# A change to a kernel

A Trainium2 kernel in raw Bass. Each change is traced through the code before it is run; then its result is given, and at the end why.

## The inputs

From the reference program:

~~~python
kernel_name = 'mk_xattn_ffn_d1_seqx_r4_4b1ec3'
~~~

The reference program's inputs, by name, type and shape:

~~~text
x: float32 [4, 512, 512]
ctx_512: float32 [4, 512, 128]
L0_xattn_Wq: float32 [128, 128]
L0_xattn_Wk: float32 [128, 128]
L0_xattn_gamma_raw: float32 []
L0_ffn_gate_w: float32 [8, 512]
L0_ffn_w1: float32 [8, 512, 352]
L0_ffn_w3: float32 [8, 512, 352]
L0_ffn_w2: float32 [8, 352, 512]
L0_ffn_sw1: float32 [512, 704]
L0_ffn_sw3: float32 [512, 704]
L0_ffn_sw2: float32 [704, 512]
~~~

## The kernel

This version passes the check below. Parts that the changes do not touch are left out, as marked.

~~~python
from contextlib import ExitStack
import concourse.bass as bass
from concourse import mybir
ALU = mybir.AluOpType
ACT = mybir.ActivationFunctionType
F32 = mybir.dt.float32
BF16 = mybir.dt.bfloat16
F16 = mybir.dt.float16
I32 = mybir.dt.int32
AX = mybir.AxisListType
RMAX = bass.bass_isa.ReduceOp.max
RADD = bass.bass_isa.ReduceOp.add
P = 128
B, N, DM = 4, 512, 512
DC = 128
HEADS, DH = 4, 32
TOPK_KEEP = int(N * 0.3)
NT = N // P
KC = DM // P
TT = B * NT
E, FI = 8, 352
FS = 2 * FI
SC = -(-FS // P)
FC = -(-FI // P)
SLOTS = 2
PAIRS = TT * P * SLOTS
ET = (PAIRS + E * (P - 1)) // P
HALVINGS = 12
BITS = 24
RANKS = 8
LN_EPS = 1e-5
SIM_SCALE = 1.0 / (float(DH) ** 0.5 * HEADS)
def landed(j, par):
    return 8 * (j + 2 - par)
def chunk_rows(width, c):
    return min(P, width - c * P)
def build(nc, x, ctxt, wq, wk, gamma, gate_w, w1, w3, w2, sw1, sw3, sw2, out, z_dram, res_dram, y_dram):
    with ExitStack() as stack:
        def sb(name, shape, dt=F32):
            return stack.enter_context(nc.sbuf_tensor(name, shape, dt))
        def sem(name):
            return stack.enter_context(nc.semaphore(name))
# ... lines 43 to 46 left out
        w13_in = w13_sb[:].rearrange("p (g k i) -> p g k i", g=2 * E + 1, k=KC)
# ... lines 48 to 51 left out
        def over_w2(at, width):
            return w2_sb[:, at:at + width]
        x1 = [over_w2(i * NT * DM, NT * DM).rearrange("p (t n) -> p t n", t=NT) for i in range(2)]
# ... lines 55 to 58 left out
        def in_room(at, width):
            return room[:, at:at + width]
        S = in_room(0, NT * N).rearrange("p (t n) -> p t n", t=NT)
        A = in_room(NT * N, NT * N).rearrange("p (t n) -> p t n", t=NT)
# ... lines 63 to 86 left out
        ssil = over_w2(4 * NT * DM + SC * N, N)
        junk = sb("junk", [P, 2, N], mybir.dt.uint8)
        gam = sb("gam", [P, 4])
        pows = sb("pows", [P, BITS + 1])
        wtab = sb("wtab", [P, BITS + 1])
        big = sb("big", [P, 1])
        tD = sb("tD", [P, NT])
        cnt = sb("cnt", [P, NT])
        okc = sb("okc", [P, NT])
        thr = sb("thr", [P, NT])
        top8 = sb("top8", [P, NT, RANKS])
        oh8 = sb("oh8", [P, NT, RANKS])
        missed = sb("missed", [P, 2])
        redo = sb("redo", [1, 1], I32)
        st1 = sb("st1", [P, NT, 6])
        mv1 = sb("mv1", [P, NT, 2])
        mv2 = sb("mv2", [P, NT, 2])
        sc1 = sb("sc1", [P, 3, NT])
        sc2 = sb("sc2", [P, 3, NT])
        mhalf = sb("mhalf", [P, NT])
        lg = sb("lg", [P, TT, E])
        ps = stack.enter_context(nc.psum_tensor("ps", [P, 8, 512], F32))
        def bank(i):
            return ps[:, i, :]
        sems = {}
        def sm(name):
            if name not in sems:
                sems[name] = sem(name)
            return sems[name]
# ... lines 116 to 138 left out
        INV_T = 2
        HG0 = 4
        EZ, EH, EHT, EY = 0, 1, 5, 6
        def store_res(sp, b):
            sp.wait_ge(sm("y_added"), NT * (b + 1))
            sp.dma_start(res_dram[b * N:(b + 1) * N].rearrange("(t p) n -> p t n", p=P), x1[b % 2]).then_inc(sm("res_out"), 16)
        @block.sync
        def _(sp):
            sp.dma_start(wqk[:, 0, :], wq[:]).then_inc(sm("wq_in"), 16)
            sp.dma_start(wqk[:, 1, :], wk[:]).then_inc(sm("wq_in"), 16)
            sp.dma_start(gw_in, gate_w[:]).then_inc(sm("wq_in"), 16)
            sp.dma_start(gam[:, 0:1], gamma[:].broadcast_to([P, 1])).then_inc(sm("gamma_in"), 16)
            def load_batch(b):
                if b == 0:
                    sp.dma_start(c_in, ctxt[b].rearrange("(t p) d -> p t d", p=P)).then_inc(sm(f"ctx_in{b % 2}"), 16)
                if b >= 2:
                    sp.wait_ge(sm("res_out"), 16 * (b - 1))
                sp.dma_start(x1[b % 2], x[b].rearrange("(t p) n -> p t n", p=P)).then_inc(sm(f"x_in{b % 2}"), 16)
            load_batch(0)
            sp.dma_start(sw13_in[:, 0], sw1.rearrange("(k p) i -> p k i", p=P)).then_inc(sm("sw13_in"), 16)
# ... lines 159 to 165 left out
            sp.wait_ge(sm("sw_high"), 2)
            for g in range(2 * E):
                src = (w1, w3)[g // E][g % E]
                sp.dma_start(w13_in[:, g + 1], src.rearrange("(k p) i -> p k i", p=P)).then_inc(sm(f"w13_in{g % 4}"), 16)
            for b in range(B):
                sp.wait_ge(sm("z_done"), NT * (b + 1))
                sp.dma_start(z_dram[b * N:(b + 1) * N].rearrange("(t p) n -> p t n", p=P), z).then_inc(sm("z_out"), 16)
                if b >= 1:
                    store_res(sp, b - 1)
# ... lines 175 to 177 left out
            sp.wait_ge(sm("res_out"), 16 * B)
            sp.wait_ge(sm("z_out"), 16 * B)
            sp.wait_ge(sm("tokid_made"), 1)
            fullf = FI // P
# ... lines 182 to 184 left out
            def store_y(j, par):
                sp.wait_ge(sm("y_done"), j + 1)
                sp.dma_start(y_dram[bass.ds(j, 1)].rearrange("a p n -> (a p) n"), ysb[par]).then_inc(sm(f"y_out{par}"), 16)
            for j in range(5):
                store_y(j, j % 2)
# ... lines 190 to 201 left out
        def _(gp):
            made = [0]
            def const(ins):
                ins.then_inc(consts, 1)
                made[0] += 1
                gp.wait_ge(consts, made[0])
            const(gp.memset(ones, 1.0))
            const(gp.memset(mhalf[:], -0.5))
            const(gp.memset(half[:], 0.5))
            for i in range(BITS + 1):
                const(gp.memset(pows[:, i:i + 1], 2.0 ** -i))
            const(gp.affine_select(out=ident[:], in_=ones, compare_op=ALU.is_equal, fill=0.0, base=0,
                                   pattern=[[-1, P]], channel_multiplier=1))
            gp.sem_inc(sm("ident_made"), 1)
            const(gp.affine_select(out=tri, in_=ones, compare_op=ALU.is_gt, fill=0.0, base=0,
                                   pattern=[[1, P]], channel_multiplier=-1))
            const(gp.iota(iota_q, pattern=[[1, P]], base=0, channel_multiplier=0, allow_small_or_imprecise_dtypes=True))
# ... lines 219 to 221 left out
            gp.sem_inc(sm("consts_made"), 1)
            step = sm("pool_step")
            steps = [0]
            def link(ins):
                ins.then_inc(step, 1)
                steps[0] += 1
                gp.wait_ge(step, steps[0])
            def norm(which):
                gp.wait_ge(sm("squares_summed"), which + 1)
                link(gp.partition_all_reduce(wnorm[:, which, 1:2], wnorm[:, which, 0:1], P, RADD))
                gp.tensor_tensor(wnorm[:, which, 2:3], wnorm[:, which, 1:2], half[:], ALU.pow).then_inc(sm("wnorm_made"), 1)
            def blend(b):
                gp.wait_ge(sm("stats1"), NT * (b + 1))
                gp.wait_ge(sm("gamma_made"), 1)
                link(gp.tensor_scalar(sc1[:, 0, :], mv1[:, :, 1], LN_EPS, None, ALU.add))
                link(gp.tensor_tensor(sc1[:, 1, :], sc1[:, 0, :], mhalf[:], ALU.pow))
                link(gp.tensor_scalar(sc1[:, 0, :], sc1[:, 1, :], gam[:, 2:3], None, ALU.mult))
                link(gp.tensor_tensor(sc1[:, 1, :], sc1[:, 0, :], mv1[:, :, 0], ALU.mult))
                link(gp.tensor_scalar(sc1[:, 2, :], sc1[:, 1, :], -1.0, None, ALU.mult))
                link(gp.tensor_scalar(sc1[:, 0, :], sc1[:, 0, :], 1.0, None, ALU.add))
                for t in range(NT):
                    gp.tensor_scalar(x1[b % 2][:, t, :], x1[b % 2][:, t, :], sc1[:, 0, t:t + 1], sc1[:, 2, t:t + 1],
                                     ALU.mult, ALU.add).then_inc(sm("blended"), 1)
            def normed(b):
                gp.wait_ge(sm("stats2"), NT * (b + 1))
                link(gp.tensor_scalar(sc2[:, 0, :], mv2[:, :, 1], LN_EPS, None, ALU.add))
                link(gp.tensor_tensor(sc2[:, 1, :], sc2[:, 0, :], mhalf[:], ALU.pow))
                link(gp.tensor_tensor(sc2[:, 0, :], sc2[:, 1, :], mv2[:, :, 0], ALU.mult))
                link(gp.tensor_scalar(sc2[:, 2, :], sc2[:, 0, :], -1.0, None, ALU.mult))
                for t in range(NT):
                    gp.tensor_scalar(z[:, t, :], x1[b % 2][:, t, :], sc2[:, 1, t:t + 1], sc2[:, 2, t:t + 1],
                                     ALU.mult, ALU.add).then_inc(sm("z_done"), 1)
            def find_missed(b):
                gp.wait_ge(sm("missed_set"), b + 1)
                gp.partition_all_reduce(missed[:, 1:2], missed[:, 0:1], P, RMAX).then_inc(sm("missed_any"), 1)
            for b in range(B):
                blend(b)
                if b == 0:
                    norm(0)
                find_missed(b)
                normed(b)
                if b == 1:
                    norm(1)
            gp.wait_ge(sm("z_out"), 16 * B)
            gp.wait_ge(sm("tokid_made"), 1)
            gp.wait_ge(sm("attn_idle"), 1)
            def gather(j, par, first):
                if not first:
                    gp.wait_ge(sm(f"gathered{par}"), landed(j - 2, par))
                    gp.sem_inc(sm("pool_pass"), 1)
                gp.tensor_copy(gidx[par][:], tokid[:, bass.ds(j, 1)]).then_inc(sm("gidx_made"), 1)
                if not first:
                    gp.wait_ge(sm("zg_turned"), j - 1)
                    gp.sem_inc(sm("pool_pass"), 1)
                gp.wait_ge(sm("gidx_made"), j + 1)
                gp.sem_inc(sm("pool_pass"), 1)
                gp.indirect_dma_start(out=zg[par], out_offset=None, in_=z_dram[:],
                                      in_offset=bass.IndirectOffsetOnAxis(ap=gidx[par][:], axis=0)).then_inc(sm(f"gathered{par}"), 16)
            for j in range(3):
                gather(j, j % 2, j < 2)
# ... lines 282 to 287 left out
            for t in range(TT):
                for s, row in ((0, row0), (1, row1)):
                    gp.indirect_dma_start(out=row[:, t, :], out_offset=None, in_=y_dram.rearrange("j p n -> (j p) n"),
                                          in_offset=bass.IndirectOffsetOnAxis(ap=posi[:, s, t:t + 1], axis=0)).then_inc(sm(f"rows_in{t}"), 16)
        ACT_TILES = {True: 2, False: 2}
        def split_tiles(b):
            n = ACT_TILES[b == 0]
            return list(range(NT - n)), list(range(NT - n, NT))
        AT_STEP = [3, 3, 3, 3]
        STEPS = SC + NT
        def squares_at(b, s):
            n = 2 * (b * STEPS + s - 5)
            return [g for g in (n, n + 1) if 0 <= g < 2 * E]
        def split_at(b, s):
            g = b * STEPS + s - STEPS - 7
            return [g] if 0 <= g < 2 * E else []
        def halving_range(s):
            return range(sum(AT_STEP[:s]), sum(AT_STEP[:s + 1])) if s < len(AT_STEP) else []
        def counted(b, i):
            before = sum(len(split_tiles(c)[1]) for c in range(b)) * HALVINGS
            return before + (i + 1) * len(split_tiles(b)[1])
        @block.scalar
        def _(act):
            act.wait_ge(sm("gamma_in"), 16)
            act.activation(gam[:, 1:2], gam[:, 0:1], ACT.Tanh, scale=0.5).then_inc(sm("gamma_tanh"), 1)
            act.wait_ge(sm("w_psum"), 1)
            act.copy(wT[:], ps[:, 0, 0:2 * DC].rearrange("p (a d) -> p a d", a=2)).then_inc(sm("w_ev"), 1)
            act.copy(gwT[:], ps[:, 1, 0:KC * E].rearrange("p (k e) -> p k e", e=E)).then_inc(sm("w_ev"), 1)
            def project(b):
                act.wait_ge(sm("ctx_turned"), b + 1)
                if b:
                    act.wait_ge(sm("qk_made"), 2 * b)
                act.copy(cT, bank(0)).then_inc(sm("cT_done"), 1)
                act.wait_ge(sm("qk_made"), 2 * b + 1)
                if b:
                    act.wait_ge(sm("sim_made"), NT * b)
                act.copy(qT, bank(1)).then_inc(sm("qk_done"), 1)
                act.wait_ge(sm("qk_made"), 2 * b + 2)
                act.copy(kT, bank(2)).then_inc(sm("qk_done"), 1)
                for t in range(NT):
                    act.wait_ge(sm("sim_made"), NT * b + t + 1)
                    if b:
                        act.wait_ge(sm("masked"), NT * b)
                    act.activation(S[:, t, :], bank((t + 3) % 4), ACT.Identity, scale=SIM_SCALE).then_inc(sm("sim_done"), 1)
                if b + 1 < B:
                    act.dma_start(c_in, ctxt[b + 1].rearrange("(t p) d -> p t d", p=P)).then_inc(sm(f"ctx_in{(b + 1) % 2}"), 16)
            def lift(b):
                act.wait_ge(sm("tA_set"), HALVINGS * b + 1)
                if b:
                    act.wait_ge(sm("z_out"), 16 * b)
                    act.wait_ge(sm("z_turned"), KC * b)
                for t in range(NT):
                    act.activation(A[:, t, :], S[:, t, :], ACT.Identity, bias=wtab[:, 0:1]).then_inc(sm("lifted"), 1)
            def tanh(b):
                for t in range(NT):
                    act.wait_ge(sm("top_done"), NT * b + t + 1)
                    act.activation(A[:, t, :], S[:, t, :], ACT.Tanh, scale=0.5).then_inc(sm("tanh_done"), 1)
            def count(b, i):
                act.wait_ge(sm("tA_set"), HALVINGS * b + i + 1)
                for t in split_tiles(b)[1]:
                    act.activation(bank(t), S[:, t, :], ACT.Sign, bias=tD[:, t:t + 1], scale=-1.0,
                                   accum_out=cnt[:, t:t + 1]).then_inc(sm("counted"), 1)
            def turn_z(b):
                for k in range(KC):
                    act.wait_ge(sm("z_turned"), KC * b + k + 1)
                    if b >= 2:
                        act.wait_ge(sm("s_up"), SC * (b - 1))
                    act.copy(zT[b % 2][:, 0, k, :], bank(k)).then_inc(sm("zT_high"), 1)
            def square_shared():
                act.wait_ge(sm("sw13_in"), 32)
                for a in range(2):
                    act.activation(w13_sb[:, (2 + a) * KC * FS:(3 + a) * KC * FS], w13_sb[:, a * KC * FS:(a + 1) * KC * FS], ACT.Square,
                                   accum_out=wsq[:, a:a + 1]).then_inc(sm("squared"), 1)
                act.activation(w13_sb[:, 4 * KC * FS:4 * KC * FS + KC * E], gwT[:].rearrange("p k e -> p (k e)"), ACT.Square,
                               accum_out=wsq[:, 2:3]).then_inc(sm("squared"), 1)
            def square_expert(g):
                act.wait_ge(sm(f"w13_in{g % 4}"), 16 * (g // 4 + 1))
                if g:
                    act.wait_ge(sm("squared"), 3 + g)
                act.activation(w13_in[:, 0], w13_in[:, g + 1], ACT.Square, accum_out=wsq[:, 3 + g:4 + g]).then_inc(sm("squared"), 1)
            def high_shared():
                act.wait_ge(sm("scaled"), 1)
                for a in range(2):
                    act.activation(sw13_v[:, a, :, 0, :], sw13_in[:, a], ACT.Identity, scale=scl[:, 0, 0:1]).then_inc(sm("sw_high"), 1)
                act.activation(gw16[:, :, 0, :], gwT[:], ACT.Identity, scale=scl[:, 0, 0:1]).then_inc(sm("sw_high"), 1)
            def high_expert(g):
                act.wait_ge(sm("scaled"), 2)
                if g:
                    act.wait_ge(sm("w_low"), g)
                act.activation(w13_v[:, g, :, 0, :], w13_in[:, g + 1], ACT.Identity, scale=scl[:, 1, 0:1]).then_inc(sm("w_high"), 1)
            def silu(b, c):
                m = chunk_rows(FS, c)
                g = SC * b + c
                act.wait_ge(sm("s_up"), g + 1)
                if g >= 1:
                    act.wait_ge(sm("hg_done"), g)
                act.activation(ssil[0:m], bank(HG0 + 2 * (c % 2))[0:m], ACT.Silu, scale=scl[0:m, 0, 1:2]).then_inc(sm("silu_done"), 1)
            project(0)
            for i in range(HALVINGS):
                count(0, i)
                if i == 0:
                    lift(0)
                if i == HALVINGS // 2:
                    square_shared()
            high_shared()
            tanh(0)
            turn_z(0)
            for b in range(B):
                if b + 1 < B:
                    project(b + 1)
                for s in range(SC + NT):
# ... lines 399 to 404 left out
                    if b + 1 < B:
                        for i in halving_range(s):
                            count(b + 1, i)
                            if i == 0:
                                lift(b + 1)
                        if s == 5:
                            tanh(b + 1)
                    elif s == 0:
# ... lines 413 to 416 left out
            def silu_e(j, par):
                act.wait_ge(sm("e_up"), j + 1)
                act.activation(esil[par], bank(EH + 2 * par)[:, 0:FI], ACT.Silu, scale=scl[:, 1, 1:2]).then_inc(sm("e_silu"), 1)
            def zg_ev(j, par):
                act.wait_ge(sm("zg_turned"), j + 1)
                act.copy(zgT[par][:, 0], bank(EZ).rearrange("p (k n) -> p k n", k=KC)).then_inc(sm("zgT_high"), 1)
            def hgT_ev(j, par):
                act.wait_ge(sm("e_hturned"), j + 1)
                act.copy(hgT[par][:, 0:FC - 1, :], bank(EHT)[:, 0:(FC - 1) * P].rearrange("p (c n) -> p c n", n=P)).then_inc(sm("hgT_done"), 1)
                last = chunk_rows(FI, FC - 1)
                act.copy(hgT[par][0:last, FC - 1, :], bank(EHT)[0:last, (FC - 1) * P:FC * P]).then_inc(sm("hgT_done"), 1)
            def e_step(s, par, lo=True):
                if not isinstance(s, int) or s < ET:
                    if not isinstance(s, int) or s >= 2:
# ... lines 431 to 449 left out
        def _(dve):
            step = sm("dve_step")
            steps = [0]
            def link(ins):
                ins.then_inc(step, 1)
                steps[0] += 1
                dve.wait_ge(step, steps[0])
            def follow(ins):
                ins.then_inc(step, 1)
                steps[0] += 1
            def settle():
                dve.wait_ge(step, steps[0])
            dve.wait_ge(sm("gamma_tanh"), 1)
            link(dve.tensor_scalar(gam[:, 2:3], gam[:, 1:2], -0.5, 0.5, ALU.mult, ALU.add))
            dve.tensor_scalar(gam[:, 3:4], gam[:, 1:2], 0.125, 0.125, ALU.mult, ALU.add).then_inc(sm("gamma_made"), 1)
            def stats1(b):
                dve.wait_ge(sm(f"x_in{b % 2}"), 16 * (b // 2 + 1))
                for t in range(NT):
                    link(dve.bn_stats(st1[:, t, :], x1[b % 2][:, t, :]))
                    dve.bn_aggr(mv1[:, t, :], st1[:, t, :]).then_inc(sm("stats1"), 1)
            def open_range(b):
                dve.wait_ge(sm("sim_done"), NT * (b + 1))
                dve.wait_ge(sm("consts_made"), 1)
                link(dve.tensor_reduce(big[:], S, AX.XY, ALU.max, apply_absolute_value=True))
                link(dve.tensor_scalar(big[:].bitcast(I32), big[:].bitcast(I32), 0x7F800000, None, ALU.bitwise_and))
                link(dve.tensor_scalar(wtab[:], pows[:], big[:, 0:1], 2.0, ALU.mult, ALU.mult))
                dve.memset(tD[:], 0.0).then_inc(sm("t_zero"), 1)
                dve.wait_ge(sm("t_zero"), b + 1)
                dve.sem_inc(sm("tA_set"), 1)
            def halve(b, i):
                dt, at = split_tiles(b)
                for t in dt:
                    follow(dve.tensor_scalar(junk[:, t, :], S[:, t, :], tD[:, t:t + 1], None, ALU.is_ge, ALU.add,
                                             accum_out=cnt[:, t:t + 1]))
                settle()
                d = slice(dt[0], dt[-1] + 1)
                a = slice(at[0], at[-1] + 1)
                link(dve.tensor_scalar(okc[:, d], cnt[:, d], float(TOPK_KEEP), -0.5, ALU.is_ge, ALU.add))
                link(dve.scalar_tensor_tensor(tD[:, d], okc[:, d], wtab[:, i:i + 1], tD[:, d], ALU.mult, ALU.add))
                dve.wait_ge(sm("counted"), counted(b, i))
                link(dve.tensor_scalar(okc[:, a], cnt[:, a], float(N - 2 * TOPK_KEEP), -0.5, ALU.is_le, ALU.add))
                ins = dve.scalar_tensor_tensor(tD[:, a], okc[:, a], wtab[:, i:i + 1], tD[:, a], ALU.mult, ALU.add)
                if i + 1 < HALVINGS:
                    ins.then_inc(sm("tA_set"), 1)
                else:
                    link(ins)
            def pick(b):
                link(dve.tensor_scalar(thr[:], tD[:], wtab[:, HALVINGS:HALVINGS + 1], None, ALU.add))
                for t in range(NT):
                    follow(dve.tensor_scalar(bank(t), S[:, t, :], thr[:, t:t + 1], None, ALU.is_lt, ALU.add,
                                             accum_out=cnt[:, t:t + 1]))
                settle()
                for t in range(NT):
                    dve.wait_ge(sm("lifted"), NT * b + t + 1)
                    follow(dve.tensor_tensor(A[:, t, :], bank(t), A[:, t, :], ALU.mult))
                settle()
                for t in range(NT):
                    dve.max(top8[:, t, :], A[:, t, :]).then_inc(sm("top_done"), 1)
                link(dve.tensor_scalar(okc[:], cnt[:], float(TOPK_KEEP - N - 1), None, ALU.add))
                link(dve.tensor_tensor(oh8[:], iota_e[:].unsqueeze(1).broadcast_to([P, NT, RANKS]),
                                       okc[:].unsqueeze(2).broadcast_to([P, NT, RANKS]), ALU.is_equal))
                link(dve.tensor_reduce(missed[:, 0:1], oh8[:], AX.XY, ALU.add))
                dve.tensor_scalar(missed[:, 0:1], missed[:, 0:1], float(NT), None, ALU.is_lt).then_inc(sm("missed_set"), 1)
                dve.wait_ge(sm("top_done"), NT * (b + 1))
                link(dve.tensor_tensor(oh8[:], oh8[:], top8[:], ALU.mult))
                link(dve.tensor_reduce(thr[:], oh8[:], AX.X, ALU.add))
                link(dve.tensor_scalar(thr[:], thr[:], wtab[:, 0:1], wtab[:, BITS:BITS + 1], ALU.subtract, ALU.subtract))
                dve.wait_ge(sm("missed_any"), b + 1)
                link(dve.tensor_copy(redo[:], missed[0:1, 1:2]))
                any_missed = dve.value_load(redo[0:1, 0:1], min_val=0, max_val=1)
                per = NT + 2
                base = (per * (BITS - HALVINGS) + 1) * b
                with dve.If(any_missed > 0):
                    with dve.Fori(HALVINGS, BITS) as i:
                        for t in range(NT):
                            dve.tensor_scalar(bank(t), S[:, t, :], tD[:, t:t + 1], None, ALU.is_ge, ALU.add,
                                              accum_out=cnt[:, t:t + 1]).then_inc(sm("redone"), 1)
                        dve.wait_ge(sm("redone"), base + NT + (i - HALVINGS) * per)
                        dve.tensor_scalar(okc[:], cnt[:], float(TOPK_KEEP), -0.5, ALU.is_ge, ALU.add).then_inc(sm("redone"), 1)
                        dve.wait_ge(sm("redone"), base + NT + 1 + (i - HALVINGS) * per)
                        dve.scalar_tensor_tensor(tD[:], okc[:], wtab[:, bass.ds(i, 1)], tD[:], ALU.mult, ALU.add).then_inc(sm("redone"), 1)
                        dve.wait_ge(sm("redone"), base + NT + 2 + (i - HALVINGS) * per)
                        dve.sem_inc(sm("dve_pass"), 1)
                    dve.tensor_scalar(thr[:], tD[:], wtab[:, BITS:BITS + 1], None, ALU.subtract).then_inc(sm("redone"), 1)
                    dve.wait_ge(sm("redone"), base + per * (BITS - HALVINGS) + 1)
                    dve.sem_inc(sm("dve_pass"), 1)
                with dve.Else():
                    dve.sem_inc(sm("redone"), per * (BITS - HALVINGS) + 1)
            def mask(b):
                for t in range(NT):
                    follow(dve.tensor_scalar(bank(t), S[:, t, :], thr[:, t:t + 1], None, ALU.is_ge))
                settle()
                for t in range(NT):
                    dve.wait_ge(sm("tanh_done"), NT * b + t + 1)
                    dve.scalar_tensor_tensor(A[:, t, :], A[:, t, :], 1.0, bank(t), ALU.add, ALU.mult).then_inc(sm("masked"), 1)
                dve.wait_ge(sm("masked"), NT * (b + 1))
                for t in range(NT):
                    dve.wait_ge(sm("blended"), NT * b + t + 1)
                    follow(dve.scalar_tensor_tensor(x1[b % 2][:, t, :], A[:, t, :], gam[:, 3:4], x1[b % 2][:, t, :], ALU.mult, ALU.add))
                settle()
            def join(b):
                for t in range(NT):
                    dve.wait_ge(sm("a_turned"), NT * b + t + 1)
                    dve.scalar_tensor_tensor(x1[b % 2][:, t, :], bank(t), gam[:, 3:4], x1[b % 2][:, t, :], ALU.mult, ALU.add).then_inc(sm("joined"), 1)
                for t in range(NT):
                    dve.wait_ge(sm("joined"), NT * b + t + 1)
                    link(dve.bn_stats(st1[:, t, :], x1[b % 2][:, t, :]))
                    dve.bn_aggr(mv2[:, t, :], st1[:, t, :]).then_inc(sm("stats2"), 1)
            def sum_squares(which):
                parts = wsq[:, 3:3 + 2 * E] if which else wsq[:, 0:3]
                dve.wait_ge(sm("squared"), (0, 3)[which] + parts.shape[1])
                dve.tensor_reduce(wnorm[:, which, 0:1], parts, AX.X, ALU.add).then_inc(sm("squares_summed"), 1)
            def scale(which):
                top = wnorm[:, which, 2:3]
                to, back = scl[:, which, 0:1], scl[:, which, 1:2]
                dve.wait_ge(sm("wnorm_made"), which + 1)
                link(dve.tensor_scalar(top.bitcast(I32), top.bitcast(I32), 0x7F800000, None, ALU.bitwise_and))
                link(dve.tensor_scalar(top, top, 2.0 ** -60, None, ALU.max))
                link(dve.reciprocal(to, top))
                link(dve.tensor_scalar(back, top, 2.0 ** -14, None, ALU.mult))
                dve.tensor_scalar(to, to, 2.0 ** 14, None, ALU.mult).then_inc(sm("scaled"), 1)
                dve.wait_ge(sm("scaled"), which + 1)
            def low_shared():
                for a in range(2):
                    dve.wait_ge(sm("sw_high"), a + 1)
                    dve.scalar_tensor_tensor(sw13_v[:, a, :, 1, :], sw13_in[:, a], scl[:, 0, 0:1], sw13_v[:, a, :, 0, :],
                                             ALU.mult, ALU.subtract).then_inc(sm("sw_low"), 1)
                dve.wait_ge(sm("sw_high"), 3)
                dve.scalar_tensor_tensor(gw16[:, :, 1, :], gwT[:], scl[:, 0, 0:1], gw16[:, :, 0, :],
                                         ALU.mult, ALU.subtract).then_inc(sm("sw_low"), 1)
            def low_expert(g):
                dve.wait_ge(sm("w_high"), g + 1)
                dve.scalar_tensor_tensor(w13_v[:, g, :, 1, :], w13_in[:, g + 1], scl[:, 1, 0:1], w13_v[:, g, :, 0, :],
                                         ALU.mult, ALU.subtract).then_inc(sm("w_low"), 1)
            def low_z(b):
                for k in range(KC):
                    dve.wait_ge(sm("zT_high"), KC * b + k + 1)
                    dve.tensor_tensor(zT[b % 2][:, 1, k, :], bank(k), zT[b % 2][:, 0, k, :], ALU.subtract).then_inc(sm("zT_done"), 1)
            def logits(b):
                dve.wait_ge(sm("lg_made"), b + 1)
                dve.tensor_scalar(lg[:, b * NT:(b + 1) * NT, :], bank(0)[:, 0:NT * E].rearrange("p (t e) -> p t e", e=E),
                                  scl[:, 0, 1:2], None, ALU.mult).then_inc(sm("lg_done"), 1)
            def hidden(b, c):
                m = chunk_rows(FS, c)
                dve.wait_ge(sm("silu_done"), SC * b + c + 1)
                if b:
                    dve.wait_ge(sm("s_down"), NT * b)
                dve.scalar_tensor_tensor(hgs[0:m, c, :], bank(HG0 + 2 * (c % 2) + 1)[0:m], scl[0:m, 0, 1:2], ssil[0:m],
                                         ALU.mult, ALU.mult).then_inc(sm("hg_done"), 1)
            def add_y(b, t):
                dve.wait_ge(sm("s_down"), NT * b + t + 1)
                dve.wait_ge(sm("z_done"), NT * (b + 1))
                dve.tensor_tensor(x1[b % 2][:, t, :], bank(HG0 + t), x1[b % 2][:, t, :], ALU.add).then_inc(sm("y_added"), 1)
            def v(i):
                return rt[:, i, :].rearrange("p (t e) -> p t e", e=E)
            def over_e(ap):
                return ap.unsqueeze(2).broadcast_to([P, TT, E])
            def over_t(ap, n=TT):
                return ap.unsqueeze(1).broadcast_to([P, n, E])
            W0, W1, POS0, POS1, Q0, J0 = 0, 1, 2, 3, 4, 6
            def route_a():
                dve.wait_ge(sm("lg_done"), B)
                link(dve.tensor_reduce(r16[:, 8, :], lg[:], AX.X, ALU.max))
                dve.tensor_tensor(v(0), lg[:], over_e(r16[:, 8, :]), ALU.subtract).then_inc(sm("lg_shifted"), 1)
            def first_of(prob, best, oh, tmp):
                link(dve.tensor_tensor(v(tmp), v(prob), over_e(best), ALU.is_equal))
                link(dve.tensor_scalar(v(tmp), v(tmp), -float(E), float(E), ALU.mult, ALU.add))
                link(dve.tensor_tensor(v(tmp), v(tmp), over_t(iota_e[:]), ALU.add))
                link(dve.tensor_reduce(r16[:, 9, :], v(tmp), AX.X, ALU.min))
                link(dve.tensor_tensor(v(oh), over_t(iota_e[:]), over_e(r16[:, 9, :]), ALU.is_equal))
# ... lines 620 to 635 left out
            def route_c():
                dve.wait_ge(sm("ranked"), 1)
                T = v(1)
# ... lines 639 to 676 left out
            def invert(c):
                s, t = c // TT, c % TT
                if c >= 2:
                    dve.wait_ge(sm("inv_used"), c - 1)
                else:
                    dve.wait_ge(sm("etab_made"), 1)
                dve.tensor_scalar(qoh[c % 2], iota_q, r16[:, Q0 + s, t:t + 1], None, ALU.is_equal).then_inc(sm("inv_made"), 1)
                dve.tensor_scalar(joh[c % 2], iota_j, r16[:, J0 + s, t:t + 1], tok[:, t:t + 1], ALU.is_equal, ALU.mult).then_inc(sm("inv_made"), 1)
            stats1(0)
            open_range(0)
            for i in range(HALVINGS):
                halve(0, i)
            sum_squares(0)
            scale(0)
            low_shared()
            pick(0)
            mask(0)
            join(0)
            low_z(0)
            logits(0)
            for b in range(B):
                if b + 1 < B:
                    stats1(b + 1)
                    open_range(b + 1)
                for s in range(SC + NT):
                    if s < SC:
                        hidden(b, s)
# ... lines 704 to 711 left out
                    if b + 1 < B:
                        for i in halving_range(s):
                            halve(b + 1, i)
                        if s == 4:
                            pick(b + 1)
                        if s == 5:
                            mask(b + 1)
                        if s == 7:
                            join(b + 1)
                    else:
                        if s == 0:
# ... lines 723 to 735 left out
            def low_row(j, par):
                dve.wait_ge(sm("zgT_high"), j + 1)
                dve.tensor_tensor(zgT[par][:, 1], bank(EZ).rearrange("p (k n) -> p k n", k=KC), zgT[par][:, 0],
                                  ALU.subtract).then_inc(sm("zgT_done"), 1)
            low_row(0, 0)
            def e_step(s, par):
# ... lines 742 to 769 left out
        def _(pe):
# ... lines 771 to 779 left out
            def similar(b):
# ... lines 781 to 788 left out
                for a in range(2):
                    pe.matmul(bank(1 + a), wT[:, a, :], cT, start=True, stop=True).then_inc(sm("qk_made"), 1)
                pe.wait_ge(sm("qk_done"), 2 * (b + 1))
                for t in range(NT):
                    pe.matmul(bank((t + 3) % 4), qT[:, t * P:(t + 1) * P], kT, start=True, stop=True).then_inc(sm("sim_made"), 1)
            def turn_a(b):
                pe.wait_ge(sm("masked"), NT * (b + 1))
                for t in range(NT):
                    for j in range(NT):
                        ins = pe.transpose(bank(t)[:, j * P:(j + 1) * P], A[:, j, t * P:(t + 1) * P], ident[:])
                    ins.then_inc(sm("a_turned"), 1)
            def turn_z(b):
                pe.wait_ge(sm("z_done"), NT * (b + 1))
                for k in range(KC):
                    for t in range(NT):
                        ins = pe.transpose(bank(k)[:, t * P:(t + 1) * P], z[:, t, k * P:(k + 1) * P], ident[:])
                    ins.then_inc(sm("z_turned"), 1)
                pe.wait_ge(sm("zT_done"), KC * (b + 1))
                for t in range(NT):
# ... lines 808 to 824 left out
            def shared_down(b, t):
                pe.wait_ge(sm("hg_done"), SC * (b + 1))
                for c in range(SC):
                    m = chunk_rows(FS, c)
                    ins = pe.matmul(bank(HG0 + t), hgs[0:m, c, t * P:(t + 1) * P], sw2_sb[0:m, c, :],
                                    start=(c == 0), stop=(c == SC - 1))
                ins.then_inc(sm("s_down"), 1)
            def invert(c):
                pe.wait_ge(sm("inv_made"), 2 * c + 2)
                pe.matmul(bank(INV_T)[:, 0:ET], qoh[c % 2], joh[c % 2], start=(c == 0), stop=(c == SLOTS * TT - 1)).then_inc(sm("inv_used"), 1)
# ... lines 835 to 838 left out
            for b in range(B):
                if b + 1 < B:
                    similar(b + 1)
                for s in range(SC + NT):
# ... lines 843 to 846 left out
                            pe.wait_ge(sm("sw2_in"), 32)
                        shared_down(b, s - SC)
                    if b + 1 < B:
                        if s == 6:
                            turn_a(b + 1)
                    else:
                        if s == 2:
                            pe.wait_ge(sm("chosen"), 1)
                            pe.matmul(bank(0)[:, 0:TT * E], tri, rt[:, 0, :], start=True, stop=True)
                            pe.matmul(bank(1)[:, 0:TT * E], ones, rt[:, 0, :], start=True, stop=True).then_inc(sm("ranked"), 1)
                        if s >= 6:
                            for c in range(SLOTS * TT * (s - 6) // 5, SLOTS * TT * (s - 5) // 5):
# ... lines 859 to 864 left out
            def turn_rows(j, par):
                pe.wait_ge(sm(f"gathered{par}"), landed(j, par))
                for k in range(KC):
                    ins = pe.transpose(bank(EZ)[:, k * P:(k + 1) * P], zg[par][:, k * P:(k + 1) * P], ident[:])
                ins.then_inc(sm("zg_turned"), 1)
# ... lines 870 to 879 left out
            def turn_hidden(j, par):
                pe.wait_ge(sm("e_hg"), j + 1)
                for c in range(FC):
                    m = chunk_rows(FI, c)
                    ins = pe.transpose(bank(EHT)[0:m, c * P:(c + 1) * P], ehg[par][:, c * P:c * P + m], ident[:])
                ins.then_inc(sm("e_hturned"), 1)
            def down(j, par):
                e = pe.value_load(etab[0:1, bass.ds(j, 1)], min_val=0, max_val=E - 1)
                pe.wait_ge(sm("hgT_done"), 2 * j + 2)
                for c in range(FC):
                    m = chunk_rows(FI, c)
                    ins = pe.matmul(bank(EY + par), hgT[par][0:m, c, :],
                                    w2_v[0:m, bass.ds(e, 1), c, :].rearrange("p a n -> p (a n)"),
                                    start=(c == 0), stop=(c == FC - 1))
                ins.then_inc(sm("e_down"), 1)
# ... lines 895 to 922 left out
_W = ["L0_ffn_gate_w", "L0_ffn_w1", "L0_ffn_w3", "L0_ffn_w2", "L0_ffn_sw1", "L0_ffn_sw3", "L0_ffn_sw2"]
def kernel(**inputs):
# ... lines 925 to 929 left out
    for name in ["x", "ctx_512", "L0_xattn_Wq", "L0_xattn_Wk", "L0_xattn_gamma_raw"] + _W:
# ... lines 931 to 934 left out
        args.append(nc.dram_tensor(f"in_{name}", a.shape, F32, kind="ExternalInput").ap())
    args.append(nc.dram_tensor("out_0", (TT * P, DM), F32, kind="ExternalOutput").ap())
    args.append(nc.dram_tensor("z_rows", (TT * P, DM), F32, kind="Internal").ap())
    args.append(nc.dram_tensor("res_rows", (TT * P, DM), F32, kind="Internal").ap())
    args.append(nc.dram_tensor("y_rows", (ET, P, DM), F32, kind="Internal").ap())
# ... lines 940 to 943 left out
~~~

## The check

Each version is built for the chip and then run in the instruction-level simulator with its race detector on. The run must end, and the outputs must be finite and agree with the reference within bounds. A version can fail by a data race, a semaphore race, a deadlock, NaN or inf, wrong values, a read of memory that it has not written, or a refusal by the build. The simulator fills memory that was never written with NaN and refuses most reads of bytes that still belong to an earlier tile.

## Change 1, to the kernel above

~~~diff
--- before.py
+++ after.py
@@ -25,7 +25,11 @@
 SLOTS = 2
 PAIRS = TT * P * SLOTS
 ET = (PAIRS + E * (P - 1)) // P
-HALVINGS = 12
+HALVINGS = 9
+SHIFT = 0.655
+RANGE = 2.25
+assert SHIFT > ((TOPK_KEEP - 1) / (N - TOPK_KEEP + 1)) ** 0.5
+assert RANGE > SHIFT + ((N - TOPK_KEEP) / TOPK_KEEP) ** 0.5
 BITS = 24
 RANKS = 8
 LN_EPS = 1e-5
@@ -87,9 +91,9 @@
         ssil = over_w2(4 * NT * DM + SC * N, N)
         junk = sb("junk", [P, 2, N], mybir.dt.uint8)
         gam = sb("gam", [P, 4])
-        pows = sb("pows", [P, BITS + 1])
-        wtab = sb("wtab", [P, BITS + 1])
-        big = sb("big", [P, 1])
+        halves = sb("halves", [P, BITS + 1])
+        mv3 = sb("mv3", [P, NT, 2])
+        sc3 = sb("sc3", [P, 8, NT])
         tD = sb("tD", [P, NT])
         cnt = sb("cnt", [P, NT])
         okc = sb("okc", [P, NT])
@@ -99,6 +103,7 @@
         missed = sb("missed", [P, 2])
         redo = sb("redo", [1, 1], I32)
         st1 = sb("st1", [P, NT, 6])
+        st3 = sb("st3", [P, NT, 6])
         mv1 = sb("mv1", [P, NT, 2])
         mv2 = sb("mv2", [P, NT, 2])
         sc1 = sb("sc1", [P, 3, NT])
@@ -209,7 +214,7 @@
             const(gp.memset(mhalf[:], -0.5))
             const(gp.memset(half[:], 0.5))
             for i in range(BITS + 1):
-                const(gp.memset(pows[:, i:i + 1], 2.0 ** -i))
+                const(gp.memset(halves[:, i:i + 1], RANGE / 2 * 2.0 ** -i))
             const(gp.affine_select(out=ident[:], in_=ones, compare_op=ALU.is_equal, fill=0.0, base=0,
                                    pattern=[[-1, P]], channel_multiplier=1))
             gp.sem_inc(sm("ident_made"), 1)
@@ -230,6 +235,23 @@
                 gp.wait_ge(sm("squares_summed"), which + 1)
                 link(gp.partition_all_reduce(wnorm[:, which, 1:2], wnorm[:, which, 0:1], P, RADD))
                 gp.tensor_tensor(wnorm[:, which, 2:3], wnorm[:, which, 1:2], half[:], ALU.pow).then_inc(sm("wnorm_made"), 1)
+            def standard(b):
+                RS, BIAS, TS, TB = 0, 1, 2, 3
+                gp.wait_ge(sm("stats3"), NT * (b + 1))
+                link(gp.tensor_scalar(sc3[:, 4, :], mv3[:, :, 1], 1e-30, None, ALU.max))
+                link(gp.tensor_tensor(sc3[:, RS, :], sc3[:, 4, :], mhalf[:], ALU.pow))
+                link(gp.tensor_tensor(sc3[:, 5, :], sc3[:, RS, :], mv3[:, :, 0], ALU.mult))
+                gp.tensor_scalar(sc3[:, BIAS, :], sc3[:, 5, :], -1.0, SHIFT, ALU.mult, ALU.add).then_inc(sm("standard_set"), 1)
+                link(gp.tensor_tensor(sc3[:, 6, :], sc3[:, 4, :], sc3[:, RS, :], ALU.mult))
+                link(gp.tensor_scalar(sc3[:, TS, :], sc3[:, 6, :], SIM_SCALE / 2, None, ALU.mult))
+                link(gp.tensor_scalar(sc3[:, 5, :], sc3[:, TS, :], -SHIFT, None, ALU.mult))
+                link(gp.tensor_scalar(sc3[:, 6, :], mv3[:, :, 0], SIM_SCALE / 2, None, ALU.mult))
+                gp.tensor_tensor(sc3[:, TB, :], sc3[:, 5, :], sc3[:, 6, :], ALU.add).then_inc(sm("tanh_set"), 1)
+            def add_a(b):
+                for t in range(NT):
+                    gp.wait_ge(sm("masked"), NT * b + t + 1)
+                    gp.wait_ge(sm("blended"), NT * b + t + 1)
+                    gp.tensor_tensor(x1[b % 2][:, t, :], x1[b % 2][:, t, :], A[:, t, :], ALU.add).then_inc(sm("a_added"), 1)
             def blend(b):
                 gp.wait_ge(sm("stats1"), NT * (b + 1))
                 gp.wait_ge(sm("gamma_made"), 1)
@@ -255,10 +277,12 @@
                 gp.wait_ge(sm("missed_set"), b + 1)
                 gp.partition_all_reduce(missed[:, 1:2], missed[:, 0:1], P, RMAX).then_inc(sm("missed_any"), 1)
             for b in range(B):
+                standard(b)
                 blend(b)
                 if b == 0:
                     norm(0)
                 find_missed(b)
+                add_a(b)
                 normed(b)
                 if b == 1:
                     norm(1)
@@ -289,11 +313,11 @@
                 for s, row in ((0, row0), (1, row1)):
                     gp.indirect_dma_start(out=row[:, t, :], out_offset=None, in_=y_dram.rearrange("j p n -> (j p) n"),
                                           in_offset=bass.IndirectOffsetOnAxis(ap=posi[:, s, t:t + 1], axis=0)).then_inc(sm(f"rows_in{t}"), 16)
-        ACT_TILES = {True: 2, False: 2}
+        ACT_TILES = {True: 2, False: 3}
         def split_tiles(b):
             n = ACT_TILES[b == 0]
             return list(range(NT - n)), list(range(NT - n, NT))
-        AT_STEP = [3, 3, 3, 3]
+        AT_STEP = [1, 2, 2, 2, 2]
         STEPS = SC + NT
         def squares_at(b, s):
             n = 2 * (b * STEPS + s - 5)
@@ -328,20 +352,16 @@
                     act.wait_ge(sm("sim_made"), NT * b + t + 1)
                     if b:
                         act.wait_ge(sm("masked"), NT * b)
-                    act.activation(S[:, t, :], bank((t + 3) % 4), ACT.Identity, scale=SIM_SCALE).then_inc(sm("sim_done"), 1)
+                    act.wait_ge(sm("standard_set"), b + 1)
+                    act.activation(S[:, t, :], bank((t + 3) % 4), ACT.Identity, scale=sc3[:, 0, t:t + 1],
+                                   bias=sc3[:, 1, t:t + 1]).then_inc(sm("sim_done"), 1)
                 if b + 1 < B:
                     act.dma_start(c_in, ctxt[b + 1].rearrange("(t p) d -> p t d", p=P)).then_inc(sm(f"ctx_in{(b + 1) % 2}"), 16)
-            def lift(b):
-                act.wait_ge(sm("tA_set"), HALVINGS * b + 1)
-                if b:
-                    act.wait_ge(sm("z_out"), 16 * b)
-                    act.wait_ge(sm("z_turned"), KC * b)
-                for t in range(NT):
-                    act.activation(A[:, t, :], S[:, t, :], ACT.Identity, bias=wtab[:, 0:1]).then_inc(sm("lifted"), 1)
             def tanh(b):
                 for t in range(NT):
                     act.wait_ge(sm("top_done"), NT * b + t + 1)
-                    act.activation(A[:, t, :], S[:, t, :], ACT.Tanh, scale=0.5).then_inc(sm("tanh_done"), 1)
+                    act.wait_ge(sm("tanh_set"), b + 1)
+                    act.activation(A[:, t, :], S[:, t, :], ACT.Tanh, scale=sc3[:, 2, t:t + 1], bias=sc3[:, 3, t:t + 1]).then_inc(sm("tanh_done"), 1)
             def count(b, i):
                 act.wait_ge(sm("tA_set"), HALVINGS * b + i + 1)
                 for t in split_tiles(b)[1]:
@@ -385,8 +405,6 @@
             project(0)
             for i in range(HALVINGS):
                 count(0, i)
-                if i == 0:
-                    lift(0)
                 if i == HALVINGS // 2:
                     square_shared()
             high_shared()
@@ -405,8 +423,6 @@
                     if b + 1 < B:
                         for i in halving_range(s):
                             count(b + 1, i)
-                            if i == 0:
-                                lift(b + 1)
                         if s == 5:
                             tanh(b + 1)
                     elif s == 0:
@@ -467,14 +483,13 @@
                 for t in range(NT):
                     link(dve.bn_stats(st1[:, t, :], x1[b % 2][:, t, :]))
                     dve.bn_aggr(mv1[:, t, :], st1[:, t, :]).then_inc(sm("stats1"), 1)
-            def open_range(b):
+            def sim_stats(b):
+                for t in range(NT):
+                    dve.wait_ge(sm("sim_made"), NT * b + t + 1)
+                    link(dve.bn_stats(st3[:, t, :], bank((t + 3) % 4)))
+                    dve.bn_aggr(mv3[:, t, :], st3[:, t, :]).then_inc(sm("stats3"), 1)
+                link(dve.memset(tD[:], RANGE / 2))
                 dve.wait_ge(sm("sim_done"), NT * (b + 1))
-                dve.wait_ge(sm("consts_made"), 1)
-                link(dve.tensor_reduce(big[:], S, AX.XY, ALU.max, apply_absolute_value=True))
-                link(dve.tensor_scalar(big[:].bitcast(I32), big[:].bitcast(I32), 0x7F800000, None, ALU.bitwise_and))
-                link(dve.tensor_scalar(wtab[:], pows[:], big[:, 0:1], 2.0, ALU.mult, ALU.mult))
-                dve.memset(tD[:], 0.0).then_inc(sm("t_zero"), 1)
-                dve.wait_ge(sm("t_zero"), b + 1)
                 dve.sem_inc(sm("tA_set"), 1)
             def halve(b, i):
                 dt, at = split_tiles(b)
@@ -485,26 +500,27 @@
                 d = slice(dt[0], dt[-1] + 1)
                 a = slice(at[0], at[-1] + 1)
                 link(dve.tensor_scalar(okc[:, d], cnt[:, d], float(TOPK_KEEP), -0.5, ALU.is_ge, ALU.add))
-                link(dve.scalar_tensor_tensor(tD[:, d], okc[:, d], wtab[:, i:i + 1], tD[:, d], ALU.mult, ALU.add))
+                link(dve.scalar_tensor_tensor(tD[:, d], okc[:, d], RANGE / 2 * 2.0 ** -i, tD[:, d], ALU.mult, ALU.add))
                 dve.wait_ge(sm("counted"), counted(b, i))
                 link(dve.tensor_scalar(okc[:, a], cnt[:, a], float(N - 2 * TOPK_KEEP), -0.5, ALU.is_le, ALU.add))
-                ins = dve.scalar_tensor_tensor(tD[:, a], okc[:, a], wtab[:, i:i + 1], tD[:, a], ALU.mult, ALU.add)
+                ins = dve.scalar_tensor_tensor(tD[:, a], okc[:, a], RANGE / 2 * 2.0 ** -i, tD[:, a], ALU.mult, ALU.add)
                 if i + 1 < HALVINGS:
                     ins.then_inc(sm("tA_set"), 1)
                 else:
                     link(ins)
             def pick(b):
-                link(dve.tensor_scalar(thr[:], tD[:], wtab[:, HALVINGS:HALVINGS + 1], None, ALU.add))
+                link(dve.tensor_scalar(thr[:], tD[:], RANGE / 2 * 2.0 ** -HALVINGS, None, ALU.add))
+                if b:
+                    dve.wait_ge(sm("z_out"), 16 * b)
+                    dve.wait_ge(sm("z_turned"), KC * b)
                 for t in range(NT):
                     follow(dve.tensor_scalar(bank(t), S[:, t, :], thr[:, t:t + 1], None, ALU.is_lt, ALU.add,
                                              accum_out=cnt[:, t:t + 1]))
+                    follow(dve.scalar_tensor_tensor(A[:, t, :], S[:, t, :], thr[:, t:t + 1], S[:, t, :], ALU.is_lt, ALU.mult))
                 settle()
                 for t in range(NT):
-                    dve.wait_ge(sm("lifted"), NT * b + t + 1)
-                    follow(dve.tensor_tensor(A[:, t, :], bank(t), A[:, t, :], ALU.mult))
-                settle()
-                for t in range(NT):
                     dve.max(top8[:, t, :], A[:, t, :]).then_inc(sm("top_done"), 1)
+            def pick_rank(b):
                 link(dve.tensor_scalar(okc[:], cnt[:], float(TOPK_KEEP - N - 1), None, ALU.add))
                 link(dve.tensor_tensor(oh8[:], iota_e[:].unsqueeze(1).broadcast_to([P, NT, RANKS]),
                                        okc[:].unsqueeze(2).broadcast_to([P, NT, RANKS]), ALU.is_equal))
@@ -513,7 +529,6 @@
                 dve.wait_ge(sm("top_done"), NT * (b + 1))
                 link(dve.tensor_tensor(oh8[:], oh8[:], top8[:], ALU.mult))
                 link(dve.tensor_reduce(thr[:], oh8[:], AX.X, ALU.add))
-                link(dve.tensor_scalar(thr[:], thr[:], wtab[:, 0:1], wtab[:, BITS:BITS + 1], ALU.subtract, ALU.subtract))
                 dve.wait_ge(sm("missed_any"), b + 1)
                 link(dve.tensor_copy(redo[:], missed[0:1, 1:2]))
                 any_missed = dve.value_load(redo[0:1, 0:1], min_val=0, max_val=1)
@@ -527,30 +542,26 @@
                         dve.wait_ge(sm("redone"), base + NT + (i - HALVINGS) * per)
                         dve.tensor_scalar(okc[:], cnt[:], float(TOPK_KEEP), -0.5, ALU.is_ge, ALU.add).then_inc(sm("redone"), 1)
                         dve.wait_ge(sm("redone"), base + NT + 1 + (i - HALVINGS) * per)
-                        dve.scalar_tensor_tensor(tD[:], okc[:], wtab[:, bass.ds(i, 1)], tD[:], ALU.mult, ALU.add).then_inc(sm("redone"), 1)
+                        dve.scalar_tensor_tensor(tD[:], okc[:], halves[:, bass.ds(i, 1)], tD[:], ALU.mult, ALU.add).then_inc(sm("redone"), 1)
                         dve.wait_ge(sm("redone"), base + NT + 2 + (i - HALVINGS) * per)
                         dve.sem_inc(sm("dve_pass"), 1)
-                    dve.tensor_scalar(thr[:], tD[:], wtab[:, BITS:BITS + 1], None, ALU.subtract).then_inc(sm("redone"), 1)
+                    dve.tensor_scalar(thr[:], tD[:], RANGE / 2 * 2.0 ** -BITS, None, ALU.subtract).then_inc(sm("redone"), 1)
                     dve.wait_ge(sm("redone"), base + per * (BITS - HALVINGS) + 1)
                     dve.sem_inc(sm("dve_pass"), 1)
                 with dve.Else():
                     dve.sem_inc(sm("redone"), per * (BITS - HALVINGS) + 1)
             def mask(b):
                 for t in range(NT):
-                    follow(dve.tensor_scalar(bank(t), S[:, t, :], thr[:, t:t + 1], None, ALU.is_ge))
+                    follow(dve.tensor_scalar(bank(t), S[:, t, :], thr[:, t:t + 1], gam[:, 3:4], ALU.is_ge, ALU.mult))
                 settle()
                 for t in range(NT):
                     dve.wait_ge(sm("tanh_done"), NT * b + t + 1)
                     dve.scalar_tensor_tensor(A[:, t, :], A[:, t, :], 1.0, bank(t), ALU.add, ALU.mult).then_inc(sm("masked"), 1)
-                dve.wait_ge(sm("masked"), NT * (b + 1))
-                for t in range(NT):
-                    dve.wait_ge(sm("blended"), NT * b + t + 1)
-                    follow(dve.scalar_tensor_tensor(x1[b % 2][:, t, :], A[:, t, :], gam[:, 3:4], x1[b % 2][:, t, :], ALU.mult, ALU.add))
-                settle()
             def join(b):
                 for t in range(NT):
                     dve.wait_ge(sm("a_turned"), NT * b + t + 1)
-                    dve.scalar_tensor_tensor(x1[b % 2][:, t, :], bank(t), gam[:, 3:4], x1[b % 2][:, t, :], ALU.mult, ALU.add).then_inc(sm("joined"), 1)
+                    dve.wait_ge(sm("a_added"), NT * b + t + 1)
+                    dve.tensor_tensor(x1[b % 2][:, t, :], bank(t), x1[b % 2][:, t, :], ALU.add).then_inc(sm("joined"), 1)
                 for t in range(NT):
                     dve.wait_ge(sm("joined"), NT * b + t + 1)
                     link(dve.bn_stats(st1[:, t, :], x1[b % 2][:, t, :]))
@@ -683,13 +694,14 @@
                 dve.tensor_scalar(qoh[c % 2], iota_q, r16[:, Q0 + s, t:t + 1], None, ALU.is_equal).then_inc(sm("inv_made"), 1)
                 dve.tensor_scalar(joh[c % 2], iota_j, r16[:, J0 + s, t:t + 1], tok[:, t:t + 1], ALU.is_equal, ALU.mult).then_inc(sm("inv_made"), 1)
             stats1(0)
-            open_range(0)
+            sim_stats(0)
             for i in range(HALVINGS):
                 halve(0, i)
             sum_squares(0)
             scale(0)
             low_shared()
             pick(0)
+            pick_rank(0)
             mask(0)
             join(0)
             low_z(0)
@@ -697,7 +709,7 @@
             for b in range(B):
                 if b + 1 < B:
                     stats1(b + 1)
-                    open_range(b + 1)
+                    sim_stats(b + 1)
                 for s in range(SC + NT):
                     if s < SC:
                         hidden(b, s)
@@ -712,11 +724,12 @@
                     if b + 1 < B:
                         for i in halving_range(s):
                             halve(b + 1, i)
-                        if s == 4:
+                        if s == 5:
                             pick(b + 1)
-                        if s == 5:
+                        if s == 6:
+                            pick_rank(b + 1)
                             mask(b + 1)
-                        if s == 7:
+                        if s == 8:
                             join(b + 1)
                     else:
                         if s == 0:
@@ -847,7 +860,7 @@
                             pe.wait_ge(sm("sw2_in"), 32)
                         shared_down(b, s - SC)
                     if b + 1 < B:
-                        if s == 6:
+                        if s == 7:
                             turn_a(b + 1)
                     else:
                         if s == 2:
~~~

### Trace

1. The diff, hunk by hunk.
- Constants: `HALVINGS` 12 to 9, `SHIFT`, `RANGE`, two asserts.
- SBUF: `pows`, `wtab`, `big` go; `halves`, `mv3`, `sc3`, `st3` come.
- Pool: memsets fill `halves`; new `standard(b)` (waits `stats3`, raises `standard_set`, `tanh_set`) and `add_a(b)` (waits `masked`, `blended`, raises `a_added`); both enter the batch loop.
- Split: `ACT_TILES` False becomes 3, `AT_STEP` [1, 2, 2, 2, 2].
- ScalarE: `project` waits `standard_set` and takes scale and bias from `sc3`; `lift` goes; `tanh` waits `tanh_set`.
- VectorE: `open_range` becomes `sim_stats`; `halve`, `pick`, `mask`, `join` rewritten; `pick_rank` split off; steps move to 5, 6, 8.
- TensorE: `turn_a` moves from step 6 to 7.

2. Constants. `TOPK_KEEP` = 153. sqrt(152/360) is about 0.650, below 0.655. sqrt(359/153) is about 1.532; plus 0.655 it is 2.187, below 2.25. The asserts hold. `AT_STEP` sums to 9 = `HALVINGS`. The SBUF change is 100 + 32 + 128 + 96 bytes in and 204 out per partition: small.

3. Are the new tables written before they are read? `halves` is filled by `const(...)` before `standard(0)` on Pool. The removed `consts_made` wait is replaced through a chain: VectorE waits `sim_done`, ScalarE raised that after `standard_set`, and Pool raised that after its constants. `sc3` slots 0 and 1 are complete at `standard_set`, 2 and 3 at `tanh_set`. Each dependent Pool read follows a `link`, which waits. Closed by those lines.

4. Does `sim_stats` collide in PSUM with the projection? VectorE reads `bank((t + 3) % 4)` after `sim_made`. ScalarE reads that bank only after `standard_set`, which needs `stats3` at `NT * (b + 1)`, so all four reads are over. TensorE may meanwhile write the next t, in another bank. Closed by the `standard_set` wait.

5. First batch by hand. Pool `standard(0)` needs `stats3` = 4. VectorE gives it once `sim_made` reaches 1 to 4. ScalarE then sees `standard_set` = 1 and raises `sim_done` to 4; VectorE raises `tA_set`. Pool goes on to `blend(0)` and `norm(0)`, which needs `squares_summed` = 1. ScalarE runs `square_shared()` at i = 4 of the count loop, so `squared` reaches 3 and VectorE's `sum_squares(0)` follows. No cycle in batch 0.

6. Does `mask` read `gam[:, 3:4]` too soon? That write is VectorE's own and raises `gamma_made` with no VectorE wait. `pick_rank` waits `missed_any`, which Pool raises after `blend(b)`, and that waited `gamma_made`. Closed there.

7. Does writing `A` in `pick` clash with earlier users? The moved waits `z_out` >= 16b and `z_turned` >= KC·b now stand in `pick`, covering what `lift` guarded. `add_a(b)` reads `A` after `masked`, and `join` waits `a_added` before it writes x1; `normed(b)` follows on Pool after `stats2`. So the x1 additions are ordered: `blended`, `a_added`, `joined`.

8. Batch 1. ScalarE at loop b = 0 enters `project(1)` and needs `standard_set` >= 2. Pool reaches `standard(1)` after `normed(0)`, which needs `stats2` = 4 from `join(0)`. VectorE has `join(0)` before the loop, and ScalarE has `tanh(0)` before it. Pool then gets `stats3` = 8 from `sim_stats(1)`. This batch proceeds.

9. Batch 2. ScalarE's loop body is `project(b + 1)` and then the s loop, so at b = 1 `project(2)` needs `standard_set` >= 3. Pool's order is `normed(1)`, then `if b == 1: norm(1)`, then `standard(2)`. `norm(1)` waits `squares_summed` >= 2. Can that arrive while ScalarE stands in `project(2)`?

10. The second increment of `squares_summed` comes from `sum_squares(1)`, which waits `squared` >= 3 + 16 = 19. Three increments come from `square_shared`, the other sixteen from `square_expert(g)`. Its schedule is `n = 2 * (b * STEPS + s - 5)` with STEPS = 6 + 4 = 10. At b = 0, s = 5 gives g = 0, 1; s = 9 gives g = 8, 9. At b = 1, s = 0 gives 10, 11; s = 1 gives 12, 13; s = 2 gives 14, 15. The call site lies in left-out ScalarE lines, but `squares_at(b, s)` is in terms of that loop's indices, and no printed ScalarE line before the loop calls `square_expert`. So `squared` stands at 13 when `project(2)` is entered.

11. Is another path available? ScalarE runs its queue in order (the Trainium skill gives ScalarE as strict FIFO), so g = 10 to 15 stay behind the blocked `act.wait_ge(sm("standard_set"), b + 1)`. Hence `squared` stays at 13, `sum_squares(1)` cannot pass 19 wherever VectorE calls it, `norm(1)` holds Pool, and `standard(2)` is never issued. The cycle is: `project(2)` → `standard_set` 3 → `norm(1)` → `squares_summed` 2 → `squared` 19 → `square_expert(10..15)` → behind `project(2)`.

12. Cross-check with `split_at`: g = 0 falls at b·10 + s = 17, that is b = 1, s = 7, and `high_expert` waits `scaled` 2. So the second scale belongs between s = 2 and s = 7 of b = 1, in accord with step 10. Before the change, Pool's wait in `norm(1)` only delayed `blend(2)`, whose `blended` was first needed in `mask(2)` at s = 5. `project(2)` needed nothing from Pool's new batch. The change makes the step's very start depend on it.

13. Remaining places. `junk` holds two tiles and VectorE counts at most two (dt = [0, 1], then [0]). The `halve` immediates and the `halves` entries used in the redo loop follow one formula, RANGE/2·2^-i. `turn_a` at step 7 follows `mask` at 6 and precedes `join` at 8.

14. Weighing. No race or unwritten read was found in the printed lines. The wait cycle of step 11 follows from program order on ScalarE and Pool, whatever the timing, and comes at the projection of the third batch. The one reservation is the left-out call site of `square_expert`. The forecast is a run that stops with ScalarE, VectorE and Pool waiting on each other.

Verdict before the run: it deadlocks (chance of passing: 4 in 100).

### Result

The version failed with a semaphore race.

~~~text
SemaphoreRace: Activation (I-862) waits for semaphore $111 w13_in0 >= 16, which can be met by SP (I-66) (incremented it to 16) and also by SP (I-78) (incremented it to 64): on hardware the wait may pass after either.
~~~

## Trying a fix

ScalarE's wait on `w13_in0` for 16 is `square_expert(0)`. SP issues the loads g = 0, 4, 8, 12 on that semaphore without a wait between them; I-66 raises it to 16 and I-78 to 64. Before the change, `lift(1)` made ScalarE wait for `z_out` >= 16 earlier. That store follows all sixteen loads on SP's queue, which likely ordered their increments before the wait. The change moved it to VectorE's `pick`, whose batch 1 call comes too late. ScalarE must have that wait before its first expert square; `square_expert` covers all sixteen. The deadlock of steps 9 to 11 stands beside it: `norm(1)` must follow `standard(2)` on Pool, so that `project(2)` can pass and reach g = 10 to 15.

~~~diff
--- before.py
+++ after.py
@@ -279,4 +279,6 @@
             for b in range(B):
                 standard(b)
+                if b == 2:
+                    norm(1)
                 blend(b)
                 if b == 0:
@@ -285,6 +287,4 @@
                 add_a(b)
                 normed(b)
-                if b == 1:
-                    norm(1)
             gp.wait_ge(sm("z_out"), 16 * B)
             gp.wait_ge(sm("tokid_made"), 1)
@@ -382,4 +382,6 @@
                                accum_out=wsq[:, 2:3]).then_inc(sm("squared"), 1)
             def square_expert(g):
+                if g == 0:
+                    act.wait_ge(sm("z_out"), 16)
                 act.wait_ge(sm(f"w13_in{g % 4}"), 16 * (g // 4 + 1))
                 if g:
~~~

`z_out` reaches 16 from `normed(0)`, which precedes `standard(1)`, so the restored wait closes no cycle. The second `z_out` increment follows `pick(1)` and its wait for the first. `standard(2)` needs only `sim_stats(2)`, and `norm(1)` still precedes `blend(2)` and the `missed_any` that `pick_rank(2)` needs. The risks are a left-out VectorE call placed otherwise than the schedule suggests, and another order that `lift` supplied. A pass is more likely than not. Chance of passing: 75 in 100.

The patched version passed the check.

The run confirms the two hunks together: no race, and no cycle at `project(2)`. Neither was tested alone, and the patched version was not run on a chip. The patch cures both faults and keeps the change. It gives up overlap between the first square and the remaining loads and z store, as `lift(1)` did. SP's load loop is another place to order them. The timing of `pick(1)` against `square_expert(0)` rested on left-out call lines.

## Why change 1 failed

The deciding rule, in the message and in the Trainium skill's DMA page, is that DMAs in flight on one semaphore can fill each other's counts. Before the change, ScalarE's `z_out` wait in `lift(1)` at s = 0 protected the squares from s = 5. The patched run passed with the same wait back on ScalarE before g = 0, and the other hunk acts on Pool only later, so it bears this edge out. A chip could be harmed: engines finish independently, so 16 can come before g = 0 has landed. The old edge had substance there, since each engine's semaphore write lands after its earlier writes and a 128-partition store uses all sixteen engines.

The second fault was not run alone. Its rule is that a wait must not stand, in queue order, ahead of the work that feeds it.

The trace in hindsight. Step 7 went wrong: "The moved waits `z_out` >= 16b and `z_turned` >= KC·b now stand in `pick`, covering what `lift` guarded." It checked only the bytes of `A`, and assumed that the wait did nothing else on ScalarE. No step looked at the counts of `w13_in`. Listing ScalarE's waits from s = 0 to s = 5 would have shown that nothing printed there still ordered it after SP's loads, and the four-way shared count was printed.

The cycle of steps 9 to 11 follows from the printed order, provided that the left-out call of `square_expert` uses `squares_at(b, s)` in that loop. It comes later, at `project(2)`, and the first run reported g = 0, so that run does not show it. The patched version does not have it: `norm(1)` now stands between `standard(2)` and `blend(2)`. Step 14 ranked the cycle first only because the earlier race was missed.

Step 12 is also off: before the change Pool's batch 2 was first needed through `missed_any` in `pick(2)` at s = 4, not `blended` at s = 5. Its conclusion survives, as g = 14, 15 come at s = 2.

To carry over. When a change moves a wait to another engine, list every later wait on the old engine that relied on it, above all waits on a semaphore that several DMAs in flight increment.
